# A change to a kernel

A Trainium2 kernel in raw Bass. Each change is traced through the code before it is run; then its result is given, and at the end why.

## The inputs

From the reference program:

~~~python
kernel_name = 'mk_decoder_postln_d1_seqx_r4_2cbf70'
~~~

The reference program's inputs, by name, type and shape:

~~~text
x: float32 [32, 256, 256]
ctx_1024: float32 [32, 77, 256]
L0_attn_time_decay: float32 [256]
L0_attn_time_first: float32 [256]
L0_attn_time_mix_k: float32 [1, 1, 256]
L0_attn_time_mix_v: float32 [1, 1, 256]
L0_attn_time_mix_r: float32 [1, 1, 256]
L0_attn_Wk: float32 [256, 256]
L0_attn_Wv: float32 [256, 256]
L0_attn_Wr: float32 [256, 256]
L0_attn_Wo: float32 [256, 256]
L0_xattn_Wq: float32 [256, 256]
L0_xattn_Wk: float32 [256, 256]
L0_xattn_Wv: float32 [256, 256]
L0_xattn_Wo: float32 [256, 256]
L0_xattn_q_norm_w: float32 [16]
L0_xattn_k_norm_w: float32 [16]
L0_ffn_w_gate: float32 [1024, 256]
L0_ffn_w_up: float32 [1024, 256]
L0_ffn_w_down: float32 [256, 1024]
~~~

## The kernel

This version passes the check below. Parts that the changes do not touch are left out, as marked.

~~~python
import math
from contextlib import ExitStack
import concourse.bass as bass
from concourse import mybir
BATCH, T, C = 32, 256, 256
S = 77
HEADS, DH = 16, 16
INNER = 1024
P = 128
J = T // P
G = C // P
HG = HEADS // G
FLAT = HG * S
NCH = -(-FLAT // P)
ROWS = [min(P, FLAT - P * n) for n in range(NCH)]
HEAD0 = [P * n // S for n in range(NCH)]
NHEAD = [(P * n + ROWS[n] - 1) // S - HEAD0[n] + 1 for n in range(NCH)]
VW = DH + 1
PAIRS = [((0, 0), (0, 1)), ((0, 2), (0, 3)), ((1, 0), (1, 1)), ((1, 2), (1, 3)), ((0, 4), (1, 4))]
NEG_INF = -1e38
PAIRS_A_LOOP = 2
MAGIC = 1.5 * 2.0 ** 23
E_MAX = 25.0
# ... lines 24 to 34 left out
def build(nc, x, xt, ctxt, vecs, wts, rope_q, rope_k, qnw, knw, wg, wu, wd, out):
    f32, bf16 = mybir.dt.float32, mybir.dt.bfloat16
    ALU, ACT, AX = mybir.AluOpType, mybir.ActivationFunctionType, mybir.AxisListType.X
    st = ExitStack()
    with st:
        def sb(name, shape, dt=f32):
            return st.enter_context(nc.sbuf_tensor(name, shape, dt))
        def sem(name):
            return st.enter_context(nc.semaphore(name))
        w_sb = sb("w_sb", [P, 8, G, C])
        WK, WV, WR, WO, XQ, XK, XV, XO = range(8)
        vec = sb("vec", [P, 5, G])
        wneg = sb("wneg", [P, G])
        ident = sb("ident", [P, P])
        identb = sb("identb", [P, P], bf16)
        ones = sb("ones", [P, P])
        half_pow = sb("half_pow", [P, J])
# ... lines 52 to 56 left out
        head_mask = sb("head_mask", [P, HG])
        neg_ind = sb("neg_ind", [P, G, FLAT], bf16)
        ones_blk = sb("ones_blk", [P, NCH, 3])
        ropeq = sb("ropeq", [P, 2, J, DH])
        ropek = sb("ropek", [S, 2, DH])
        nw = sb("nw", [P, 2, DH])
        nw_sw = sb("nw_sw", [P, 2, DH])
        qa_t = sb("qa_t", [P, J, HEADS, DH])
        qb_t = sb("qb_t", [P, J, HEADS, DH])
        ka_t = sb("ka_t", [S, HEADS, DH])
        kb_t = sb("kb_t", [S, HEADS, DH])
        wg_q = sb("wg_q", [P, G, INNER], bf16)
        wu_q = sb("wu_q", [P, G, INNER], bf16)
        wd_q = sb("wd_q", [P, INNER // P, C], bf16)
        wsum = sb("wsum", [P, 3])
        wmean = sb("wmean", [P, 3])
        winv = sb("winv", [P, 3])
        wd127 = sb("wd127", [P, 3])
# ... lines 75 to 77 left out
        x_tok = [sb(f"x_tok{i}", [P, J, C]) for i in range(2)]
        x_t = [sb(f"x_t{i}", [P, G, 1 + T]) for i in range(2)]
# ... lines 80 to 113 left out
        ctx_t = [sb(f"ctx_t{i}", [P, G, S]) for i in range(2)]
# ... lines 115 to 124 left out
        kb = sb("kb", [S, C])
        kab = sb("kab", [S, C])
        kr = sb("kr", [S, C])
# ... lines 128 to 130 left out
        v_blk = [sb(f"v_blk{i}", [P, G, NCH, 3 * VW]) for i in range(2)]
        x1_t = sb("x1_t", [P, G, T])
        qsq = sb("qsq", [P, J * C])
        q_sb = sb("q_sb", [P, J * C])
        qss = sb("qss", [P, J * HEADS])
        qms = sb("qms", [P, J * HEADS])
        qrs = sb("qrs", [P, J * HEADS])
        qln = sb("qln", [P, J * HEADS])
        qr0 = sb("qr0", [P, J * HEADS])
        qnt = [sb(f"qnt{i}", [P, J * HEADS]) for i in range(3)]
        qa = sb("qa", [P, J * C])
        qb = sb("qb", [P, J * C])
        qab = sb("qab", [P, J * C])
        qr = sb("qr", [P, J, C])
        q_t = [sb(f"q_t{i}", [P, G, T]) for i in range(2)]
        q_tb = [sb(f"q_tb{i}", [P, G, T], bf16) for i in range(2)]
        m_pad = sb("m_pad", [P, J, P], bf16)
        m_t = sb("m_t", [P, T], bf16)
        p_t = sb("p_t", [P, len(PAIRS), 2, T])
        rden = sb("rden", [P, J, HEADS])
        o_n = sb("o_n", [P, J, C])
# ... lines 152 to 158 left out
        x_int = sb("x_int", [P, J, C])
        xq_t = sb("xq_t", [P, G, T], bf16)
        gate_silu = sb("gate_silu", [P, 2, 512])
        hid = sb("hid", [P, J, INNER])
        hmax = sb("hmax", [P, J])
        hmax_up = sb("hmax_up", [P, J])
        hmax_clip = sb("hmax_clip", [P, J])
        hmax_rec = sb("hmax_rec", [P, J])
        hid_scale = sb("hid_scale", [P, J])
# ... lines 168 to 182 stand in the diff
        sums_ready = sem("sums_ready")
        x_loaded = [sem(f"x_loaded{i}") for i in range(2)]
        xt_loaded = [sem(f"xt_loaded{i}") for i in range(2)]
        ctx_loaded = [sem(f"ctx_loaded{i}") for i in range(2)]
        v_placed = [sem(f"v_placed{i}") for i in range(2)]
        stored = [sem(f"stored{i}") for i in range(2)]
# ... lines 189 to 210 left out
        veps_ready = [sem(f"veps_ready{i}") for i in range(3)]
# ... lines 212 to 264 left out
        def wait(eng, s, value):
            if not (isinstance(value, int) and value <= 0):
                eng.wait_ge(s, value)
        def lagged(m, p, lag):
            parity = (p - lag) % 2
# ... lines 270 to 281 stand in the diff
                    step(PAIRS_A_LOOP * n + i // 2, i % 2)
            for i in range(depth):
                step(LAST + i // 2, i % 2)
        block = st.enter_context(nc.Block())
        @block.sync
        def _(sp):
            x_v = x.rearrange("b (j p) c -> b p j c", p=P)
            xt_v = xt.rearrange("b (g p) t -> b p g t", p=P)
            ctx_v = ctxt.rearrange("b (g p) s -> b p g s", p=P)
            out_v = out.rearrange("b (j p) c -> b p j c", p=P)
            def load_x(b, p, m):
                if isinstance(b, int) and b < 2:
                    return
                wait(sp, x_ready[0], b - 1)
                sp.dma_start(x_t[p][:, :, 1:1 + T], xt_v[b]).then_inc(xt_loaded[p], 16)
                sp.dma_start(x_tok[p][:, :, :], x_v[b]).then_inc(x_loaded[p], 16)
            def load_context(b, p, m):
                if isinstance(b, int) and b < 2:
                    return
                wait(sp, kv_ready, b - 1)
                sp.dma_start(ctx_t[p][:, :, :], ctx_v[b]).then_inc(ctx_loaded[p], 16)
            def place_values(b, p, m):
                wait(sp, kcopy_ready, 3 * b + 3)
                wait(sp, o_ready, 2 * b - 2)
                for r, h, n, q, k in V_PIECES:
                    c0 = (h - HEAD0[n]) * VW
                    sp.dma_start(v_blk[p][q:q + k, :, n, c0:c0 + DH],
                                 v_sb[p][r:r + k, :].rearrange("s (g h d) -> s g h d", g=G, d=DH)[:, :, h, :]
                                 ).then_inc(v_placed[p], 16)
# ... lines 311 to 403 stand in the diff
                pool.tensor_tensor(out=ms[:, :], in0=src[:, :], in1=rms_eps[0:ms.shape[0], 0:ms.shape[1]], op=ALU.add
                                   ).then_inc(ms_ready, 1)
            def rms_newton(ms, r0, nt, rs, ln_ready, nt_ready, rs_ready, prev, b):
                wait(pool, ln_ready, 2 * b + 2)
                pool.tensor_tensor(out=nt[0][:, :], in0=r0[:, :], in1=r0[:, :], op=ALU.mult).then_inc(nt_ready, 1)
                pool.wait_ge(nt_ready, 3 * b + 1)
                pool.tensor_tensor(out=nt[1][:, :], in0=nt[0][:, :], in1=ms[:, :], op=ALU.mult).then_inc(nt_ready, 1)
                pool.wait_ge(nt_ready, 3 * b + 2)
                pool.tensor_tensor(out=nt[2][:, :], in0=newton_a[0:ms.shape[0], 0:ms.shape[1]], in1=nt[1][:, :],
                                   op=ALU.subtract).then_inc(nt_ready, 1)
                pool.wait_ge(nt_ready, 3 * b + 3)
                wait(pool, *prev)
                pool.tensor_tensor(out=rs[:, :], in0=nt[2][:, :], in1=r0[:, :], op=ALU.mult).then_inc(rs_ready, 1)
            def ln_scale(i, b):
                wait(pool, var_ready[i], b + 1)
                pool.tensor_tensor(out=mneg[i][:, :], in0=zeros[:, :], in1=mv[i][:, :, 0], op=ALU.subtract)
                pool.tensor_tensor(out=veps[i][:, :], in0=mv[i][:, :, 1], in1=ln_eps[:, :], op=ALU.add
                                   ).then_inc(veps_ready[i], 1)
                wait(pool, veps_ready[i], b + 1)
                wait(pool, x_ready[i], b)
                pool.tensor_tensor(out=rstd[i][:, :], in0=veps[i][:, :], in1=half_pow[:, 0:J], op=ALU.pow
                                   ).then_inc(rstd_ready[i], 1)
                wait(pool, rstd_ready[i], b + 1)
                pool.tensor_tensor(out=nmean[i][:, :], in0=mneg[i][:, :], in1=rstd[i][:, :], op=ALU.mult
                                   ).then_inc(nmean_ready[i], 1)
            def halves(t, k):
                return t.rearrange("p (h d) -> p h d", d=DH)[:, :, 8 * k:8 * k + 8]
            def q_rope(b):
                wait(pool, qcopy_ready, 2 * b + 2)
                qbt = qb_t[:, :, :, :].rearrange("p j h d -> p (j h d)")
                pool.tensor_tensor(out=qa[:, :], in0=q_sb[:, :], in1=qa_t[:, :, :, :].rearrange("p j h d -> p (j h d)"),
                                   op=ALU.mult)
                for k in range(2):
                    last = pool.tensor_tensor(out=halves(qb[:, :], k), in0=halves(q_sb[:, :], 1 - k),
                                              in1=halves(qbt, k), op=ALU.mult)
# ... lines 439 to 441 left out
                pool.tensor_tensor(out=qab[:, :], in0=qa[:, :], in1=qb[:, :], op=ALU.add).then_inc(qrope_ready, 1)
            def k_rope(b):
                wait(pool, kcopy_ready, 3 * b + 3)
                kbt = kb_t[:, :, :].rearrange("p h d -> p (h d)")
                pool.tensor_tensor(out=ka[:, :], in0=k_sb[:, :], in1=ka_t[:, :, :].rearrange("p h d -> p (h d)"), op=ALU.mult)
# ... lines 447 to 451 left out
                pool.tensor_tensor(out=kab[:, :], in0=ka[:, :], in1=kb[:, :], op=ALU.add).then_inc(krope_ready, 1)
            def k_scale(b):
# ... lines 454 to 456 left out
                pool.tensor_tensor(out=kr[:, :].rearrange("p (h d) -> p h d", d=DH),
                                   in0=kab[:, :].rearrange("p (h d) -> p h d", d=DH),
                                   in1=krs[:, :, None].broadcast_to([S, HEADS, DH]), op=ALU.mult).then_inc(krope_ready, 1)
            def k_blocks(b, p):
                wait(pool, kts_ready, b + 1)
                wait(pool, st_ready, 5 * b - 5)
                for dst in (k_blkb[p], k_blk[p]):
                    last = pool.tensor_tensor(out=dst[:, :, :].rearrange("p g (h s) -> p g h s", h=HG),
                                              in0=kt[:, :, None, :].broadcast_to([P, G, HG, S]),
                                              in1=head_mask[:, None, :, None].broadcast_to([P, G, HG, S]),
                                              op=ALU.mult)
# ... lines 468 to 476 left out
            def rwkv_dx(b, p, m):
                pool.wait_ge(xt_loaded[p], 16 * m + 16)
                wait(pool, mix_ready, 3 * b)
                pool.tensor_tensor(out=dx[:, :, :], in0=x_t[p][:, :, 1:1 + T], in1=x_t[p][:, :, 0:T], op=ALU.subtract
                                   ).then_inc(dx_ready, 1)
            def rwkv_den(b):
# ... lines 483 to 485 left out
                pool.tensor_tensor(out=den_cur[:, :, :], in0=e_cur[:, :, :], in1=bb[:, :, 0:T], op=ALU.add).then_inc(den_ready, 1)
            def rwkv_num(b):
# ... lines 488 to 490 left out
                pool.tensor_tensor(out=num[:, :, :], in0=cur_v[:, :, :], in1=aa[:, :, 0:T], op=ALU.add).then_inc(num_ready, 1)
            def body(s):
# ... lines 493 to 498 left out
                if s[1]: rwkv_den(s[1][0])
                if s[2]: q_newton(s[2][0])
                if s[2]: k_mean(s[2][0])
                if s[2]: k_rope(s[2][0])
                if s[2]: k_newton(s[2][0])
# ... lines 504 to 510 stand in the diff
            act.wait_ge(vec_loaded, 16)
# ... lines 512 to 518 stand in the diff
                sc.preload_act_table_set(name)
            def x1_transposed(b):
                act.wait_ge(x1t_ready, b + 1)
                sc.activation(flat(x1_t[:, :, :]), pr[:, :], ACT.Copy).then_inc(x1ts_ready, 1)
            def x2_integers(b):
                act.wait_ge(xqt_ready, b + 1)
                sc.activation(flat(xq_t[:, :, :]), pt[:, :], ACT.Identity, bias=magic_n[:, 0:1]).then_inc(xqts_ready, 1)
# ... lines 526 to 536 left out
            def q_copies(b):
                act.wait_ge(q_ready, b + 1)
                wait(act, qss_ready, b)
                sc.activation(qsq[:, :], pk[:, :], ACT.Square, scale=DH ** -0.5).then_inc(qcopy_ready, 1)
                wait(act, qrope_ready, 2 * b)
                sc.activation(q_sb[:, :], pk[:, :], ACT.Copy).then_inc(qcopy_ready, 1)
            def q_transposed(b, p):
                act.wait_ge(qt_ready, b + 1)
                wait(act, st_ready, 5 * b - 5)
                sc.activation(flat(q_t[p][:, :, :]), pr[:, :], ACT.Copy).then_inc(qts_ready, 1)
                sc.activation(flat(q_tb[p][:, :, :]), pr[:, :], ACT.Copy).then_inc(qtb_ready, 1)
            def context_copies(b, p, m):
                act.wait_ge(kv_ready, b + 1)
                wait(act, krope_ready, 3 * b)
                sc.activation(ksq[:, :], pk[0:S, 0:C], ACT.Square, scale=DH ** -0.5).then_inc(kcopy_ready, 1)
                sc.activation(k_sb[:, :], pk[0:S, 0:C], ACT.Copy).then_inc(kcopy_ready, 1)
                wait(act, v_placed[p], 16 * len(V_PIECES) * m)
                sc.activation(v_sb[p][:, :], pk[0:S, C:2 * C], ACT.Copy).then_inc(kcopy_ready, 1)
            def keys_transposed(b):
                act.wait_ge(kt_ready, b + 1)
                wait(act, kblk_ready, b)
                sc.activation(flat(kt[:, :, :]), pr[:, 0:G * S], ACT.Copy).then_inc(kts_ready, 1)
# ... lines 559 to 561 left out
            def weight(b, n):
                dst, src, scale = ((e_new, d_new, 1.0), (e_old, d_old, -1.0), (e_cur, d_cur, 1.0), (e_r, rneg, 1.0))[n]
                act.wait_ge(d_ready[n], b + 1)
                wait(act, rw_ready, b)
                sc.activation(dst[:, :, :], src[:, :, :], ACT.Exp, scale=scale).then_inc(e_ready[n], 1)
            def reciprocal(b):
                act.wait_ge(den2_ready, b + 1)
                sc.activation(ln_den[:, :, :], den[:, :, :], ACT.Ln, scale=2.0 ** -LN_SHIFT).then_inc(ln_ready, 1)
                act.wait_ge(ln_ready, b + 1)
                sc.activation(rec_den[:, :, :], ln_den[:, :, :], ACT.Exp, scale=-1.0, bias=ln_bias[:, 0:1]).then_inc(rec0_ready, 1)
# ... lines 572 to 574 left out
            def numerators(b, q):
# ... lines 576 to 579 left out
                sc.activation(flat(p_t[0:k, q, :, :]), pb[q % 2][0:k, :], ACT.Exp).then_inc(pt_ready, 1)
# ... lines 581 to 608 left out
            def attention_transposed(b):
                act.wait_ge(ot_ready, b + 1)
                sc.activation(flat(o_t[:, :, :]), pb0[:, :], ACT.Copy).then_inc(ots_ready, 1)
            def body(s):
# ... lines 613 to 615 left out
                if s[1]: reciprocal(s[1][0])
# ... lines 617 to 638 left out
                if s[2]: maxima_transposed(s[2][0])
                if s[3]: gate(s[3][0], 2)
                if s[3]: gate(s[3][0], 3)
                tables("natural_log_exp_and_others")
                if s[2]: numerators(s[2][0], 0)
                if s[1]: power_q(s[1][0])
# ... lines 645 to 659 stand in the diff
                        last = nc.tensor.transpose(dst[:, g * T + j * P:g * T + (j + 1) * P],
                                                   src[:, j, g * P:(g + 1) * P], ident[:, :])
                last.then_inc(ready, 1)
            def project(dst, src, w, ready):
                for j in range(J):
                    for g in range(G):
                        last = mm(dst[:, j * C:(j + 1) * C], src[:, g, j * P:(j + 1) * P], w_sb[:, w, g, :],
                                  start=g == 0, stop=g == G - 1)
                last.then_inc(ready, 1)
            def rwkv_in(b, n):
                w, dst = ((WK, pk), (WR, pr), (WV, pv))[n]
# ... lines 671 to 677 left out
                for o in range(G):
                    for g in range(G):
                        last = mm(dst[:, o * T:(o + 1) * T], w_sb[:, w, g, o * P:(o + 1) * P], mix[:, n, g, :],
                                  start=g == 0, stop=g == G - 1)
                last.then_inc(kvr_ready[n], 1)
            def rwkv_out(b):
                pe.wait_ge(rw_ready, b + 1)
                project(pv, rw, WO, wo_ready)
# ... lines 686 to 689 left out
            def queries(b):
                pe.wait_ge(x1ts_ready, b + 1)
                wait(pe, z_ready, b + 2 if b_next(b) else 0)
                project(pk, x1_t, XQ, q_ready)
# ... lines 694 to 696 left out
            def keys_values(b, p, m):
                pe.wait_ge(ctx_loaded[p], 16 * m + 16)
                pe.wait_ge(qcopy_ready, 2 * b + 2)
                for n, w in enumerate((XK, XV)):
# ... lines 701 to 726 left out
            def shifted(b, p, q):
# ... lines 728 to 731 left out
                for s, (g, n) in enumerate(PAIRS[q]):
                    cols = slice(n * P, n * P + ROWS[n])
                    dst = pb[q % 2][0:ROWS[n], s * T:(s + 1) * T]
# ... lines 735 to 779 left out
            def down(b, j):
# ... lines 781 to 785 left out
                for n in range(INNER // P):
                    last = mm(pg[:, 0:C], hq_t[:, j, n, :], wd_q[:, n, :], start=n == 0, stop=n == INNER // P - 1)
# ... lines 788 to 790 left out
            def body(s):
# ... lines 792 to 820 left out
                if s[3]: shifted(s[3][0], s[3][1], 1)
                if s[0]: rwkv_in(s[0][0], 0)
                if s[3]: shifted(s[3][0], s[3][1], 2)
                if s[3]: shifted(s[3][0], s[3][1], 3)
                if s[3]: shifted(s[3][0], s[3][1], 4)
                if s[2]: q_transpose(s[2][0])
# ... lines 827 to 867 stand in the diff
            def rwkv_mix(b, p, n):
                dve.wait_ge(dx_ready, b + 1)
                wait(dve, kvr_ready[n], b)
                for g in range(G):
                    last = v.scalar_tensor_tensor(out=mix[:, n, g, :], in0=dx[:, g, :],
                                                  scalar=vec[:, (0, 2, 1)[n], g:g + 1],
                                                  in1=x_t[p][:, g, 0:T], op0=ALU.mult, op1=ALU.add)
                last.then_inc(mix_ready, 1)
            def rwkv_max(b):
                dve.wait_ge(kvr_ready[0], b + 1)
                for g in range(G):
                    last = v.tensor_tensor_scan(pp[:, g, 1:1 + T], wneg[:, g:g + 1].broadcast_to([P, T]),
                                                pk[:, g * T:(g + 1) * T], NEG_INF, ALU.add, ALU.max)
                last.then_inc(pp_ready, 1)
            def rwkv_z(b):
                dve.wait_ge(pp_ready, b + 1)
                v.tensor_tensor(out=z[:, :, :], in0=pk[:, :].rearrange("p (g t) -> p g t", g=G), in1=pp[:, :, 0:T],
                                op=ALU.subtract).then_inc(z_ready, 1)
            def rwkv_exponent(b, n):
                dst, c, op, lim = ((d_new, 3, ALU.min, 0.0), (d_old, 3, ALU.max, 0.0), (d_cur, 4, ALU.min, E_MAX))[n]
# ... lines 888 to 891 left out
                for g in range(G):
                    last = v.tensor_scalar(dst[:, g, :], z[:, g, :], vec[:, c, g:g + 1], lim, ALU.add, op)
                last.then_inc(d_ready[n], 1)
            def rwkv_r(b):
                dve.wait_ge(kvr_ready[1], b + 1)
                wait(dve, e_ready[3], b)
                v.tensor_scalar(rneg[:, :, :], pr[:, :].rearrange("p (g t) -> p g t", g=G), -1.0, R_MAX, ALU.mult, ALU.min
                                ).then_inc(d_ready[3], 1)
            def rwkv_v(b):
                dve.wait_ge(e_ready[0], b + 1)
                dve.wait_ge(kvr_ready[2], b + 1)
                v.tensor_tensor(out=ev[:, :, :], in0=e_new[:, :, :], in1=pv[:, :].rearrange("p (g t) -> p g t", g=G),
                                op=ALU.mult).then_inc(ev_ready, 1)
            def rwkv_current(b):
# ... lines 906 to 908 left out
                v.tensor_tensor(out=cur_v[:, :, :], in0=e_cur[:, :, :], in1=pv[:, :].rearrange("p (g t) -> p g t", g=G),
                                op=ALU.mult).then_inc(cur_ready, 1)
# ... lines 911 to 924 left out
            def rwkv_den2(b):
                dve.wait_ge(e_ready[3], b + 1)
                dve.wait_ge(den_ready, b + 1)
                v.scalar_tensor_tensor(out=den[:, :, :], in0=e_r[:, :, :], scalar=1.0, in1=den_cur[:, :, :],
                                       op0=ALU.add, op1=ALU.mult).then_inc(den2_ready, 1)
            def rwkv_newton(b, n):
                if n == 0:
                    dve.wait_ge(rec0_ready, b + 1)
                    v.tensor_tensor(out=newton_t[:, :, :], in0=den[:, :, :], in1=rec_den[:, :, :], op=ALU.mult).then_inc(newton_ready, 1)
                elif n == 1:
                    dve.wait_ge(newton_ready, 2 * b + 1)
                    v.scalar_tensor_tensor(out=rec_neg[:, :, :], in0=newton_t[:, :, :], scalar=2.0, in1=rec_den[:, :, :],
                                           op0=ALU.subtract, op1=ALU.mult).then_inc(newton_ready, 1)
                else:
# ... lines 939 to 941 left out
                    v.scalar_tensor_tensor(out=rw[:, :, :], in0=rec_neg[:, :, :], scalar=-1.0, in1=num[:, :, :],
                                           op0=ALU.mult, op1=ALU.mult).then_inc(rw_ready, 1)
            def ffn_quantise(b, p, n):
# ... lines 945 to 951 left out
                elif n == 2:
# ... lines 953 to 956 left out
                    v.reciprocal(amax_rec[:, :], amax_clip[:, :]).then_inc(amax_ready, 1)
                elif n == 3:
                    dve.wait_ge(amax_ready, 4 * b + 3)
                    v.tensor_scalar(x_scale[:, :], amax_rec[:, :], 127.0, None, ALU.mult).then_inc(amax_ready, 1)
# ... lines 961 to 977 left out
            def ffn_scale(b, n):
                if n == 0:
                    dve.wait_ge(hmax_ready, 2 * b + 2)
                    v.tensor_tensor(out=hmax_up[:, :], in0=hmax[:, :], in1=up_scale[:, :], op=ALU.mult).then_inc(hscale_ready, 1)
# ... lines 982 to 984 left out
                elif n == 2:
                    dve.wait_ge(hscale_ready, 4 * b + 2)
                    v.tensor_scalar(down_scale[:, :], hmax_clip[:, :], wd127[:, 2:3], None, ALU.mult)
                    v.reciprocal(hmax_rec[:, :], hmax_clip[:, :]).then_inc(hscale_ready, 1)
                else:
                    dve.wait_ge(hscale_ready, 4 * b + 3)
                    wait(dve, hu_ready, 2 * b)
                    v.scalar_tensor_tensor(out=hid_scale[:, :], in0=hmax_rec[:, :], scalar=127.0, in1=up_scale[:, :],
                                           op0=ALU.mult, op1=ALU.mult).then_inc(hscale_ready, 1)
            def ffn_residual(b, j, p):
                dve.wait_ge(down_ready, 2 * b + j + 1)
                wait(dve, x_ready[2], b)
                v.scalar_tensor_tensor(out=raw[2][:, j, :], in0=pg[:, 0:C], scalar=down_scale[:, j:j + 1], in1=x2[p][:, j, :],
                                       op0=ALU.mult, op1=ALU.add).then_inc(raw_ready[2], 1)
            def rwkv_residual(b, p, m):
                dve.wait_ge(wo_ready, b + 1)
                dve.wait_ge(x_loaded[p], 16 * m + 16)
                wait(dve, x_ready[0], b)
                v.tensor_tensor(out=raw[0][:, :, :].rearrange("p j c -> p (j c)"), in0=pv[:, :],
                                in1=x_tok[p][:, :, :].rearrange("p j c -> p (j c)"), op=ALU.add).then_inc(raw_ready[0], 1)
# ... lines 1005 to 1012 left out
            def q_scaled(b):
# ... lines 1014 to 1016 left out
                v.tensor_tensor(out=qr[:, :, :].rearrange("p j (h d) -> p (j h) d", d=DH),
                                in0=qab[:, :].rearrange("p (h d) -> p h d", d=DH),
                                in1=qrs[:, :, None].broadcast_to([P, J * HEADS, DH]), op=ALU.mult).then_inc(qr_ready, 1)
            def maxima(b, n):
# ... lines 1021 to 1023 left out
                v.tensor_reduce(out=m_pad[:, j, h0:h0 + 4],
                                in_=pb[1 - n % 2][:, 0:4 * S].rearrange("p (h s) -> p h s", s=S),
                                axis=AX, op=ALU.max).then_inc(max_ready, 1)
            def normalise(b, j):
                dve.wait_ge(o_ready, 2 * b + j + 1)
                o_v = pb[j][:, 0:HEADS * VW].rearrange("p (h w) -> p h w", w=VW)
                v.reciprocal(rden[:, j, :], o_v[:, :, DH]).then_inc(rden_ready, 1)
                dve.wait_ge(rden_ready, 2 * b + j + 1)
                v.tensor_tensor(out=o_n[:, j, :].rearrange("p (h d) -> p h d", d=DH), in0=o_v[:, :, 0:DH],
                                in1=rden[:, j, :, None].broadcast_to([P, HEADS, DH]), op=ALU.mult).then_inc(on_ready, 1)
            def attention_residual(b, p):
                dve.wait_ge(xo_ready, b + 1)
                wait(dve, x_ready[1], b)
                v.tensor_tensor(out=raw[1][:, :, :].rearrange("p j c -> p (j c)"), in0=pb1[:, :],
                                in1=x1[p][:, :, :].rearrange("p j c -> p (j c)"), op=ALU.add).then_inc(raw_ready[1], 1)
            def body(s):
# ... lines 1040 to 1085 left out
                if s[4]: ffn_hidden_max(s[4][0], 0)
                if s[5]: ln_aggregate(2, s[5][0])
                if s[2]: q_squares(s[2][0])
                if s[4]: ffn_gate(s[4][0], 2)
                if s[0]: rwkv_mix(s[0][0], s[0][1], 0)
                if s[2]: k_squares(s[2][0])
# ... lines 1092 to 1098 stand in the diff
    from concourse.bass_utils import run_bass_kernel_spmd
    a = {k: np.asarray(v) for k, v in inputs.items()}
    def rope(rows, theta, scale):
        freqs = theta ** (-np.arange(0, DH, 2, dtype=np.float32) / DH)
        ang = np.arange(rows, dtype=np.float32)[:, None] * freqs[None, :].astype(np.float32)
        cos, sin = np.cos(ang), np.sin(ang)
        return (np.stack([np.concatenate([cos, cos], 1), np.concatenate([-sin, sin], 1)]) * scale).astype(np.float32)
    xattn = [f"L0_xattn_{n}" for n in ("Wq", "Wk", "Wv", "Wo")]
    arrays = {
# ... lines 1108 to 1110 left out
        "vecs": np.ascontiguousarray(np.stack(
            [a[f"L0_attn_{n}"].reshape(G, P) for n in ("time_mix_k", "time_mix_v", "time_mix_r", "time_decay", "time_first")]
        ).transpose(2, 0, 1)),
        "wts": np.stack([np.ascontiguousarray(a[n].T) for n in
                         [f"L0_attn_{n}" for n in ("Wk", "Wv", "Wr", "Wo")] + xattn]),
        "rope_q": rope(T, 32.0, DH ** -0.5),
        "rope_k": rope(S, 1000.0, 1.0),
# ... lines 1118 to 1125 left out
    args.append(nc.dram_tensor("out", (BATCH, T, C), mybir.dt.float32, kind="ExternalOutput").ap())
# ... lines 1127 to 1129 left out
~~~

## The check

Each version is built for the chip and then run in the instruction-level simulator with its race detector on. The run must end, and the outputs must be finite and agree with the reference within bounds. A version can fail by a data race, a semaphore race, a deadlock, NaN or inf, wrong values, a read of memory that it has not written, or a refusal by the build. The simulator fills memory that was never written with NaN and refuses most reads of bytes that still belong to an earlier tile.

## Change 1, to the kernel above

~~~diff
--- before.py
+++ after.py
@@ -168,15 +168,19 @@
         down_scale = sb("down_scale", [P, J])
         hid_int = sb("hid_int", [P, J, INNER])
         hq_t = sb("hq_t", [P, 2, 8, P], bf16)
-        stage = hid[:, :, :].rearrange("p j n -> p (j n)")
-        stage2 = hid_int[:, :, :].rearrange("p j n -> p (j n)")
+        stages = [hid[:, :, :].rearrange("p j n -> p (j n)"), hid_int[:, :, :].rearrange("p j n -> p (j n)"),
+                  p_t[:, 0:4, :, :].rearrange("p q s t -> p (q s t)")]
         pk, pv, pr, pb0, pb1, pg, pu, pt = [st.enter_context(nc.psum_tensor(n, [P, 512], f32))
                                             for n in ("pk", "pv", "pr", "pb0", "pb1", "pg", "pu", "pt")]
         pb = [pb0, pb1]
         vec_loaded = sem("vec_loaded")
         w_loaded = sem("w_loaded")
-        stage_loaded = sem("stage_loaded")
+        rwkv_w_loaded = sem("rwkv_w_loaded")
+        rope_loaded = sem("rope_loaded")
+        stage_loaded = [sem(f"stage_loaded{i}") for i in range(3)]
         pool_setup = sem("pool_setup")
+        consts_ready = sem("consts_ready")
+        tables_ready = sem("tables_ready")
         dve_setup = sem("dve_setup")
         round_ready = sem("round_ready")
         act_setup = sem("act_setup")
@@ -270,12 +274,13 @@
             before = (p - lag - parity) // 2
             return 2 * m + (p - lag), parity, m + before
         LAST = BATCH // 2
-        def schedule(eng, body, depth):
+        def schedule(eng, body, depth, warm):
             def step(m, p):
                 body([lagged(m, p, lag) if not isinstance(m, int) or 0 <= 2 * m + p - lag < BATCH else None
                       for lag in range(depth + 1)])
             first = (depth + 2 + 2 * PAIRS_A_LOOP - 1) // (2 * PAIRS_A_LOOP) * PAIRS_A_LOOP
             for i in range(2 * first):
+                warm(i)
                 step(i // 2, i % 2)
             with eng.Fori(first // PAIRS_A_LOOP, LAST // PAIRS_A_LOOP) as n:
                 for i in range(2 * PAIRS_A_LOOP):
@@ -311,93 +316,111 @@
             def store(b, p, m):
                 wait(sp, x_ready[2], b + 1)
                 sp.dma_start(out_v[b], outb[p][:, :, :]).then_inc(stored[p], 16)
-            sp.dma_start(vec[:, :, :], vecs).then_inc(vec_loaded, 16)
-            for i in range(2):
+            def load_weight(n, ready):
+                sp.dma_start(w_sb[:, n, :, :], wts[n].rearrange("(g p) o -> p g o", p=P)).then_inc(ready, 16)
+            def load_inputs(i):
                 sp.dma_start(x_t[i][:, :, 1:1 + T], xt_v[i]).then_inc(xt_loaded[i], 16)
                 sp.dma_start(x_tok[i][:, :, :], x_v[i]).then_inc(x_loaded[i], 16)
                 sp.dma_start(ctx_t[i][:, :, :], ctx_v[i]).then_inc(ctx_loaded[i], 16)
-            for n in range(8):
-                sp.dma_start(w_sb[:, n, :, :], wts[n].rearrange("(g p) o -> p g o", p=P)).then_inc(w_loaded, 16)
-            sp.dma_start(ropeq[:, :, :, :], rope_q.rearrange("n (j p) d -> p n j d", p=P)).then_inc(w_loaded, 16)
-            sp.dma_start(ropek[:, :, :], rope_k.rearrange("n s d -> s n d")).then_inc(w_loaded, 16)
+            sp.dma_start(vec[:, :, :], vecs).then_inc(vec_loaded, 16)
+            sp.dma_start(x_t[0][:, :, 1:1 + T], xt_v[0]).then_inc(xt_loaded[0], 16)
+            for n in (WK, WR, WV):
+                load_weight(n, rwkv_w_loaded)
+            sp.dma_start(x_tok[0][:, :, :], x_v[0]).then_inc(x_loaded[0], 16)
+            sp.dma_start(ctx_t[0][:, :, :], ctx_v[0]).then_inc(ctx_loaded[0], 16)
+            for n in (WO, XQ, XK, XV, XO):
+                load_weight(n, w_loaded)
+            load_inputs(1)
+            sp.dma_start(ropeq[:, :, :, :], rope_q.rearrange("n (j p) d -> p n j d", p=P)).then_inc(rope_loaded, 16)
+            sp.dma_start(ropek[:, :, :], rope_k.rearrange("n s d -> s n d")).then_inc(rope_loaded, 16)
             for n, w in enumerate((qnw, knw)):
-                sp.dma_start(nw[:, n, :], w[None, :].broadcast_to([P, DH])).then_inc(w_loaded, 16)
+                sp.dma_start(nw[:, n, :], w[None, :].broadcast_to([P, DH])).then_inc(rope_loaded, 16)
                 for k in range(2):
                     sp.dma_start(nw_sw[:, n, 8 * k:8 * k + 8],
-                                 w[None, 8 - 8 * k:16 - 8 * k].broadcast_to([P, 8])).then_inc(w_loaded, 16)
+                                 w[None, 8 - 8 * k:16 - 8 * k].broadcast_to([P, 8])).then_inc(rope_loaded, 16)
             for n, (w, t) in enumerate(((wg, G), (wu, G), (wd, INNER // P))):
-                if n:
-                    sp.wait_ge(dve_setup, 4 * n)
-                sp.dma_start(hid[:, :, :].rearrange("p j n -> p (j n)").rearrange("p (t n) -> p t n", t=t),
-                             w.rearrange("(t p) n -> p t n", p=P)).then_inc(stage_loaded, 16)
-            sp.wait_ge(pool_setup, 4)
+                sp.dma_start(stages[n].rearrange("p (t n) -> p t n", t=t),
+                             w.rearrange("(t p) n -> p t n", p=P)).then_inc(stage_loaded[n], 16)
+            def warm(i):
+                if i == 2:
+                    sp.wait_ge(pool_setup, 4)
             def body(s):
                 if s[6]: store(*s[6])
                 if s[0]: load_x(*s[0])
                 if s[2]: place_values(*s[2])
                 if s[0]: load_context(*s[0])
-            schedule(sp, body, 6)
+            schedule(sp, body, 6, warm)
             for p in range(2):
                 sp.wait_ge(stored[p], 16 * LAST)
         @block.gpsimd
         def _(pool):
             for p in range(2):
-                pool.memset(v_blk[p][:, :, :, :], 0.0)
                 pool.memset(x_t[p][:, :, 0:1], 0.0)
-            pool.memset(ones_blk[:, :, :], 1.0)
             pool.memset(pp[:, :, 0:1], NEG_INF)
             pool.memset(aa[:, :, 0:1], 0.0)
             pool.memset(bb[:, :, 0:1], 0.0)
-            pool.memset(m_pad[:, :, :], 0.0)
-            pool.memset(ones[:, :], 1.0)
-            pool.memset(ident[:, :], 0.0)
-            pool.memset(identb[:, :], 0.0)
-            pool.memset(neg_ind[:, :, :], 0.0)
             pool.memset(magic_p[:, :], MAGIC)
             pool.memset(magic_n[:, :], -MAGIC)
             pool.memset(ln_bias[:, :], -LN_SHIFT * math.log(2.0))
-            pool.memset(head_mask[:, :], 1.0).then_inc(pool_setup, 1)
-            pool.wait_ge(pool_setup, 1)
-            pool.affine_select(out=head_mask[:, :], in_=head_mask[:, :], compare_op=ALU.is_ge, fill=0.0,
-                               base=0, pattern=[[-DH, HG]], channel_multiplier=1)
-            for n in range(NCH):
-                pool.affine_select(out=ones_blk[:, n, :], in_=ones_blk[:, n, :], compare_op=ALU.is_ge, fill=0.0,
-                                   base=P * n - S * HEAD0[n], pattern=[[-S, 3]], channel_multiplier=1)
-            for m in (ident, identb):
-                pool.affine_select(out=m[:, :], in_=m[:, :], compare_op=ALU.not_equal, fill=1.0,
-                                   base=0, pattern=[[-1, P]], channel_multiplier=1)
-            pool.affine_select(out=neg_ind[:, :, :].rearrange("p g (h s) -> p g h s", h=HG),
-                               in_=neg_ind[:, :, :].rearrange("p g (h s) -> p g h s", h=HG),
-                               compare_op=ALU.not_equal, fill=-1.0, base=0,
-                               pattern=[[-HG, G], [-1, HG], [0, S]], channel_multiplier=1).then_inc(pool_setup, 1)
-            pool.wait_ge(pool_setup, 2)
-            pool.affine_select(out=head_mask[:, :], in_=head_mask[:, :], compare_op=ALU.is_ge, fill=0.0,
-                               base=DH - 1, pattern=[[DH, HG]], channel_multiplier=-1)
-            for n in range(NCH):
-                pool.affine_select(out=ones_blk[:, n, :], in_=ones_blk[:, n, :], compare_op=ALU.is_ge, fill=0.0,
-                                   base=S * HEAD0[n] + S - 1 - P * n, pattern=[[S, 3]], channel_multiplier=-1)
             pool.memset(ln_eps[:, :], LN_EPS)
             pool.memset(zeros[:, :], 0.0)
             pool.memset(rms_eps[:, :], RMS_EPS)
             pool.memset(newton_a[:, :], 1.5 * 2.0 ** (1 / 3))
             pool.memset(newton_bias[:, :], -math.log(2.0) / 3)
-            pool.memset(half_pow[:, :], -0.5).then_inc(pool_setup, 1)
-            pool.wait_ge(pool_setup, 3)
-            for p in range(2):
-                for g in range(G):
-                    last = pool.tensor_copy(v_blk[p][:, g, :, :].rearrange("p n (l w) -> p n l w", w=VW)[:, :, :, DH],
-                                            ones_blk[:, :, :])
-            last.then_inc(pool_setup, 1)
-            pool.wait_ge(w_loaded, 16 * 16)
-            for j in range(J):
-                for h in range(HEADS):
-                    pool.tensor_tensor(out=qa_t[:, j, h, :], in0=ropeq[:, 0, j, :], in1=nw[:, 0, :], op=ALU.mult)
-                    pool.tensor_tensor(out=qb_t[:, j, h, :], in0=ropeq[:, 1, j, :], in1=nw_sw[:, 0, :], op=ALU.mult)
-            for h in range(HEADS):
-                pool.tensor_tensor(out=ka_t[:, h, :], in0=ropek[:, 0, :], in1=nw[0:S, 1, :], op=ALU.mult)
-                last = pool.tensor_tensor(out=kb_t[:, h, :], in0=ropek[:, 1, :], in1=nw_sw[0:S, 1, :], op=ALU.mult)
-            last.then_inc(pool_setup, 1)
-            pool.wait_ge(pool_setup, 5)
+            pool.memset(half_pow[:, :], -0.5).then_inc(consts_ready, 1)
+            pool.wait_ge(consts_ready, 1)
+            def matrices():
+                pool.memset(ones[:, :], 1.0)
+                pool.memset(ident[:, :], 0.0)
+                pool.memset(identb[:, :], 0.0)
+                for p in range(2):
+                    pool.memset(v_blk[p][:, :, :, :], 0.0)
+                pool.memset(ones_blk[:, :, :], 1.0)
+                pool.memset(m_pad[:, :, :], 0.0)
+                pool.memset(neg_ind[:, :, :], 0.0)
+                pool.memset(head_mask[:, :], 1.0).then_inc(pool_setup, 1)
+                pool.wait_ge(pool_setup, 1)
+                pool.affine_select(out=head_mask[:, :], in_=head_mask[:, :], compare_op=ALU.is_ge, fill=0.0,
+                                   base=0, pattern=[[-DH, HG]], channel_multiplier=1)
+                for n in range(NCH):
+                    pool.affine_select(out=ones_blk[:, n, :], in_=ones_blk[:, n, :], compare_op=ALU.is_ge, fill=0.0,
+                                       base=P * n - S * HEAD0[n], pattern=[[-S, 3]], channel_multiplier=1)
+                for m in (ident, identb):
+                    pool.affine_select(out=m[:, :], in_=m[:, :], compare_op=ALU.not_equal, fill=1.0,
+                                       base=0, pattern=[[-1, P]], channel_multiplier=1)
+                pool.affine_select(out=neg_ind[:, :, :].rearrange("p g (h s) -> p g h s", h=HG),
+                                   in_=neg_ind[:, :, :].rearrange("p g (h s) -> p g h s", h=HG),
+                                   compare_op=ALU.not_equal, fill=-1.0, base=0,
+                                   pattern=[[-HG, G], [-1, HG], [0, S]], channel_multiplier=1).then_inc(pool_setup, 1)
+                pool.wait_ge(pool_setup, 2)
+                pool.affine_select(out=head_mask[:, :], in_=head_mask[:, :], compare_op=ALU.is_ge, fill=0.0,
+                                   base=DH - 1, pattern=[[DH, HG]], channel_multiplier=-1)
+                for n in range(NCH):
+                    last = pool.affine_select(out=ones_blk[:, n, :], in_=ones_blk[:, n, :], compare_op=ALU.is_ge,
+                                              fill=0.0, base=S * HEAD0[n] + S - 1 - P * n, pattern=[[S, 3]],
+                                              channel_multiplier=-1)
+                last.then_inc(pool_setup, 1)
+                pool.wait_ge(pool_setup, 3)
+                for p in range(2):
+                    for g in range(G):
+                        last = pool.tensor_copy(v_blk[p][:, g, :, :].rearrange("p n (l w) -> p n l w", w=VW)[:, :, :, DH],
+                                                ones_blk[:, :, :])
+                last.then_inc(pool_setup, 1)
+            def rope_tables():
+                pool.wait_ge(rope_loaded, 16 * 8)
+                for j in range(J):
+                    for n, dst, w in ((0, qa_t, nw), (1, qb_t, nw_sw)):
+                        pool.tensor_tensor(out=dst[:, j, :, :], in0=ropeq[:, n, j, None, :].broadcast_to([P, HEADS, DH]),
+                                           in1=w[:, 0, None, :].broadcast_to([P, HEADS, DH]), op=ALU.mult)
+                for n, dst, w in ((0, ka_t, nw), (1, kb_t, nw_sw)):
+                    last = pool.tensor_tensor(out=dst[:, :, :], in0=ropek[:, n, None, :].broadcast_to([S, HEADS, DH]),
+                                              in1=w[0:S, 1, None, :].broadcast_to([S, HEADS, DH]), op=ALU.mult)
+                last.then_inc(tables_ready, 1)
+                pool.wait_ge(tables_ready, 1)
+            def warm(i):
+                if i == 1:
+                    matrices()
+                    rope_tables()
             def rms_mean(src, ms, src_ready, ms_ready, ln_ready, b):
                 wait(pool, src_ready, b + 1)
                 wait(pool, ln_ready, 2 * b)
@@ -504,7 +527,7 @@
                 if s[2]: k_scale(s[2][0])
                 if s[1]: rwkv_num(s[1][0])
                 if s[2]: k_blocks(s[2][0], s[2][1])
-            schedule(pool, body, 5)
+            schedule(pool, body, 5, warm)
         @block.scalar
         def _(act):
             sc = nc.scalar
@@ -512,7 +535,7 @@
             sc.activation(vec[:, 3, :], vec[:, 3, :], ACT.Exp).then_inc(act_setup, 1)
             act.wait_ge(act_setup, 1)
             sc.activation(wneg[:, :], vec[:, 3, :], ACT.Copy, scale=-1.0).then_inc(act_setup, 1)
-            act.wait_ge(pool_setup, 5)
+            act.wait_ge(consts_ready, 1)
             def flat(t):
                 return t.rearrange("p a b -> p (a b)")
             def tables(name):
@@ -645,15 +668,20 @@
                 if s[2]: numerators(s[2][0], 1)
                 if s[2]: numerators(s[2][0], 2)
                 if s[0]: weight(s[0][0], 3)
-            schedule(act, body, 5)
+            schedule(act, body, 5, lambda i: None)
         @block.tensor
         def _(pe):
             mm = nc.tensor.matmul
-            pe.wait_ge(pool_setup, 5)
-            for n in range(3):
-                pe.wait_ge(dve_setup, 1 + 4 * n)
-                mm(pt[:, n:n + 1], ones[:, :], wsum[:, n:n + 1], start=True, stop=True).then_inc(sums_ready, 1)
-            pe.wait_ge(dve_setup, 13)
+            pe.wait_ge(rwkv_w_loaded, 16 * 3)
+            def warm(i):
+                if i == 1:
+                    pe.wait_ge(pool_setup, 4)
+                    pe.wait_ge(w_loaded, 16 * 5)
+                if i == 2:
+                    pe.wait_ge(dve_setup, 1)
+                    mm(pt[:, 0:3], ones[:, :], wsum[:, :], start=True, stop=True).then_inc(sums_ready, 1)
+                if i == 4:
+                    pe.wait_ge(dve_setup, 6)
             def transposes(dst, src, ready):
                 for g in range(G):
                     for j in range(J):
@@ -827,41 +855,52 @@
                 if s[3]: attend(s[3][0], s[3][1], s[3][2], 0)
                 if s[3]: attend(s[3][0], s[3][1], s[3][2], 1)
                 if s[2]: keys_transpose(s[2][0])
-            schedule(pe, body, 5)
+            schedule(pe, body, 5, warm)
         @block.vector
         def _(dve):
             v = nc.vector
-            for n, dst in enumerate((wg_q, wu_q, wd_q)):
-                flat = dst[:, :, :].rearrange("p t n -> p (t n)")
-                dve.wait_ge(stage_loaded, 16 * n + 16)
-                v.tensor_reduce(out=wsum[:, n:n + 1], in_=stage, axis=AX, op=ALU.add,
-                                apply_absolute_value=True).then_inc(dve_setup, 1)
-                dve.wait_ge(sums_ready, n + 1)
-                v.tensor_scalar(wmean[:, n:n + 1], pt[:, n:n + 1], 1.0 / (C * INNER), 1e-5, ALU.mult, ALU.max
+            dve.wait_ge(act_setup, 2)
+            dve.wait_ge(consts_ready, 1)
+            def weight_sums():
+                for n in range(3):
+                    dve.wait_ge(stage_loaded[n], 16)
+                    last = v.tensor_reduce(out=wsum[:, n:n + 1], in_=stages[n], axis=AX, op=ALU.add,
+                                           apply_absolute_value=True)
+                last.then_inc(dve_setup, 1)
+            def weight_scales():
+                dve.wait_ge(sums_ready, 1)
+                v.tensor_scalar(wmean[:, :], pt[:, 0:3], 1.0 / (C * INNER), 1e-5, ALU.mult, ALU.max).then_inc(dve_setup, 1)
+                dve.wait_ge(dve_setup, 2)
+                v.tensor_scalar(wd127[:, :], wmean[:, :], 1.0 / 127.0, None, ALU.mult)
+                v.reciprocal(winv[:, :], wmean[:, :]).then_inc(dve_setup, 1)
+                dve.wait_ge(dve_setup, 3)
+            def weight_integers(n, k):
+                v.tensor_scalar(stages[n], stages[n], winv[:, n:n + 1], MAGIC, ALU.mult, ALU.add).then_inc(round_ready, 1)
+                dve.wait_ge(round_ready, 2 * k + 1)
+                v.tensor_scalar(stages[n], stages[n], MAGIC, 1.0, ALU.subtract, ALU.min).then_inc(round_ready, 1)
+                dve.wait_ge(round_ready, 2 * k + 2)
+                v.tensor_scalar((wg_q, wu_q, wd_q)[n][:, :, :].rearrange("p t n -> p (t n)"), stages[n], -1.0, None, ALU.max
                                 ).then_inc(dve_setup, 1)
-                dve.wait_ge(dve_setup, 4 * n + 2)
-                v.tensor_scalar(wd127[:, n:n + 1], wmean[:, n:n + 1], 1.0 / 127.0, None, ALU.mult)
-                v.reciprocal(winv[:, n:n + 1], wmean[:, n:n + 1]).then_inc(dve_setup, 1)
-                dve.wait_ge(dve_setup, 4 * n + 3)
-                v.tensor_scalar(stage2, stage, winv[:, n:n + 1], MAGIC, ALU.mult, ALU.add
-                                ).then_inc(dve_setup, 1)
-                dve.wait_ge(dve_setup, 4 * n + 4)
-                v.tensor_scalar(stage2, stage2, MAGIC, 1.0, ALU.subtract, ALU.min).then_inc(round_ready, 1)
-                dve.wait_ge(round_ready, n + 1)
-                last = v.tensor_scalar(flat, stage2, -1.0, None, ALU.max)
-            last.then_inc(dve_setup, 1)
-            dve.wait_ge(dve_setup, 13)
-            dve.wait_ge(act_setup, 2)
-            dve.wait_ge(pool_setup, 5)
+            def warm(i):
+                if i == 1:
+                    weight_sums()
+                if i == 2:
+                    weight_scales()
+                    weight_integers(2, 0)
+                if i == 3:
+                    weight_integers(1, 1)
+                    weight_integers(0, 2)
+                if i == 4:
+                    dve.wait_ge(dve_setup, 6)
             def ln_stats(i, b):
+                wait(dve, veps_ready[i], b)
                 wait(dve, raw_ready[i], (2 * b + 2) if i == 2 else b + 1)
                 for j in range(J):
                     last = v.bn_stats(stats[i][:, j, :], raw[i][:, j, :])
                 last.then_inc(stats_ready[i], 1)
             def ln_aggregate(i, b):
-                dve.wait_ge(dve_setup, 13)
+                dve.wait_ge(consts_ready, 1)
                 dve.wait_ge(stats_ready[i], b + 1)
-                wait(dve, veps_ready[i], b)
                 for j in range(J):
                     last = v.bn_aggr(mv[i][:, j, :], stats[i][:, j, :])
                 last.then_inc(var_ready[i], 1)
@@ -1092,7 +1131,7 @@
                 if s[1]: rwkv_v(s[1][0])
                 if s[0]: rwkv_mix(s[0][0], s[0][1], 1)
                 if s[4]: ffn_gate(s[4][0], 3)
-            schedule(dve, body, 5)
+            schedule(dve, body, 5, warm)
 def kernel(**inputs):
     import numpy as np
     import concourse.bacc as bacc
~~~

### Trace

1. The hunks, in order.
   - Declarations: `stages` = hid, hid_int and `p_t[:, 0:4]`; new semaphores `rwkv_w_loaded`, `rope_loaded`, `stage_loaded[3]`, `consts_ready`, `tables_ready`.
   - `schedule` gains `warm(i)`, called before each peeled step.
   - SP: loads are reordered and counted on more semaphores; `pool_setup` is waited for at i == 2.
   - Pool: constants first; matrices and rope tables at i == 1; rope tables built with broadcasts.
   - ACT: waits for `consts_ready`.
   - PE: waits split over i = 0, 1, 2, 4; one three-column sum into pt.
   - DVE: weight work spread over i = 1, 2, 3; the `veps_ready` wait moves from `ln_aggregate` to `ln_stats`.

2. Trip counts. For depth 5, `first` = (5+2+4-1)//4*2 = 4; for depth 6, 11//4*2 = 4. Eight peeled steps run on every engine, so every warm index up to 4 is reached. The loop covers n = 2 to 7, then the tail. At peeled step i only lags 0 to i are not None. No warm work repeats in the loop.

3. DMA counts. `rwkv_w_loaded`: WK, WR, WV, 3*16 = 48, awaited as `16 * 3`. `w_loaded`: five weights, awaited as `16 * 5`. `rope_loaded`: ropeq, ropek, then two passes of one nw and two nw_sw, 2 + 6 = 8, awaited as `16 * 8`. Each `stage_loaded[n]` gets 16. Every wait is for the full total, so no partial count can satisfy it.

4. Stage shapes. hid: 2*1024 = 2048 columns, viewed as t = 2 by 1024. p_t[:, 0:4]: 4*2*256 = 2048, viewed as t = 8 by 256, matching wd. The slice is contiguous within a partition. No new SBUF tensor is added.

5. Does PE use a weight or matrix too early? At step 0 only lag 0 work runs; the printed one is `rwkv_in`, which reads `w_sb` at WK, WR, WV, covered by 48. Step 1 first runs `pe.wait_ge(pool_setup, 4)` and the 80 wait, covering ident, identb, ones, neg_ind and WO to XO. Some of the PE body is left out, but rwkv output and the transposes need data from later lags.

6. Pool counts. `pool_setup` goes 1 (memsets), 2 (first selects), 3 (second selects), 4 (v_blk copies), with a wait between dependent stages. head_mask's second select is issued before the `last` that increments to 3; each Q7 core takes its share in order and the instruction completes only when all cores are done. The constants are followed by `pool.wait_ge(consts_ready, 1)`. Rope tables end with a wait for `tables_ready`, before `q_rope` at lag 2. The broadcast operands have shapes [128,16,16] and [77,16,16], equal to the outputs, and are SBUF only, legal on Pool.

7. DVE no longer waits for `pool_setup`. It reads x_t column 0 and the pp initials: both memset before `consts_ready`, which DVE awaits at the start. Is that ordered? `maxima` reads pb scores produced by PE after its step 1 wait for `pool_setup` 4; the PE increment carries the order on. ACT biases magic_n, ln_bias, newton_bias are also before `consts_ready`.

8. SP and v_blk. `place_values` is at lag 2, first at i = 2, right after `warm(2)` waits for 4. The DMA cannot meet the memset or the ones column copy.

9. Weight chain. `dve_setup`: sums 1, wmean 2, winv 3, integers 4, 5, 6. PE awaits 1 at i = 2, then writes pt[:, 0:3] with ones [128,128] and wsum [128,3]; DVE awaits `sums_ready` 1. `round_ready` values for k = 0, 1, 2 are 1,2; 3,4; 5,6, and each wait 2k+1, 2k+2 matches. The first op reads winv after the wait for 3. In-place operands overlap exactly, not partially, so two-port mode does no harm. The arithmetic per element is unchanged.

10. p_t as stage 2. `numerators` on ACT at its step 2 writes p_t for b = 0. Can it overtake `weight_integers(2, 0)`? Its input comes from `shifted`, which subtracts maxima, and these come from DVE `maxima` for b = 0. DVE cannot be in that at step 0 or 1: q_squares is lag 2, so q, scores and maxima follow `warm(2)` on the strict FIFO queue. The last read of p_t is issued ahead of them, so the chain closes. hid and hid_int are rewritten only from ffn data: `ffn_gate` is lag 4 on DVE, after `warm(3)`.

11. pt. Could another access meet the sum matmul or the DVE read of pt? The printed reader `x2_integers` needs x_int, made by DVE well after `warm(2)`. A transposed maximum, if it uses pt, needs `maxima`, also after. No printed early-lag work uses pt; rwkv uses pk, pr, pv. The bank is free.

12. wg_q, wu_q, wd_q. PE waits for 6 at i == 4. If gate matmuls began at PE step 3, they would need xq_t, which derives from DVE ffn work; ACT's gate at lag 3 pairs with PE one lag later, as numerators (2) and shifted (3) do. The lag of PE's gate is not printed.

13. Deadlock? DVE `warm(2)` waits for PE `warm(2)`, which waits for DVE `warm(1)` and PE steps 0 and 1. A cycle would need PE step 1 to await DVE step 2. The printed lags align: mix at s[0] on DVE feeds rwkv_in at s[0] on PE, q_squares s[2] and q_transpose s[2]. PE `warm(1)` awaits Pool `warm(1)`, preceded by Pool step 0, where the only printed lag 0 kind of work, `rwkv_dx`, needs DMA and `mix_ready` 0. PE `warm(4)` awaits 6, reached at DVE `warm(3)`, before DVE step 3 body. No cycle is seen.

14. `veps_ready` move. mv is overwritten by `bn_aggr` of b after veps of b-1 has read it. `ln_stats` of b precedes `ln_aggregate` of b on DVE by `stats_ready[i]` b+1, so the guard still stands earlier in the queue. mneg is issued before veps on Pool, whose increment therefore follows it. Could the earlier wait hang? Pool's veps of b-1 needs `var_ready[i]` b, made by the aggregate of b-1, which must already be issued since `stats[i]` is single. Pool's queue in between is partly left out, but the gap is about one step.

15. Forecast. Counts, shapes and first writes agree. The riskiest new access is staging wd in p_t against `numerators`; it is closed by DVE issuing `weight_integers(2, 0)` in `warm(2)` ahead of every maximum that numerators depend on. What remains is a hang from unprinted body order, which no printed line supports. A pass is expected.

Verdict before the run: it passes the check (chance of passing: 83 in 100).

### Result

The version passed the check. It also gave the right result on a Trainium2 chip.

## Why change 1 passed

A near version deadlocked:

~~~text
DeadlockException: Deadlock detected!
simulate(): machine quiescent with 43 timeline(s) still parked — deadlock:
  core 0 I-1593: parked on SemWait { wait: SyncWait { sync_type: semaphore, id: 145, ant_name: Some("den2_ready"), wait_mode: sem_ge_imm, wait_value: Some(1), wait_reg: None }, receive_overhead_ns: 8 }
  core 0 I-3052: parked on SemWait { wait: SyncWait { sync_type: semaphore, id: 149, ant_name: Some("rw_ready"), wait_mode: sem_ge_imm, wait_value: Some(1), wait_reg: None }, receive_overhead_ns: 29 }
[cut]
~~~

From that version to this one:

~~~diff
--- before.py
+++ after.py
@@ -875,9 +875,9 @@
                 v.reciprocal(winv[:, :], wmean[:, :]).then_inc(dve_setup, 1)
                 dve.wait_ge(dve_setup, 3)
-            def weight_integers(n):
+            def weight_integers(n, k):
                 v.tensor_scalar(stages[n], stages[n], winv[:, n:n + 1], MAGIC, ALU.mult, ALU.add).then_inc(round_ready, 1)
-                dve.wait_ge(round_ready, 2 * n + 1)
+                dve.wait_ge(round_ready, 2 * k + 1)
                 v.tensor_scalar(stages[n], stages[n], MAGIC, 1.0, ALU.subtract, ALU.min).then_inc(round_ready, 1)
-                dve.wait_ge(round_ready, 2 * n + 2)
+                dve.wait_ge(round_ready, 2 * k + 2)
                 v.tensor_scalar((wg_q, wu_q, wd_q)[n][:, :, :].rearrange("p t n -> p (t n)"), stages[n], -1.0, None, ALU.max
                                 ).then_inc(dve_setup, 1)
@@ -887,8 +887,8 @@
                 if i == 2:
                     weight_scales()
-                    weight_integers(2)
+                    weight_integers(2, 0)
                 if i == 3:
-                    weight_integers(1)
-                    weight_integers(0)
+                    weight_integers(1, 1)
+                    weight_integers(0, 2)
                 if i == 4:
                     dve.wait_ge(dve_setup, 6)
~~~

The change reorders the weight staging: `weight_integers(2, 0)` runs in `warm(2)`, then `weight_integers(1, 1)` and `weight_integers(0, 2)` in `warm(3)`. All calls share `round_ready`, each adding 2, so the waits must follow call order. `dve.wait_ge(round_ready, 2 * k + 1)` and `2 * k + 2` do that: k = 0, 1, 2 ask for 1 and 2, 3 and 4, 5 and 6, each value supplied by the instruction just issued.

The near version computed the target from the weight index. Its first call, `weight_integers(2)`, raised the count to 1 and asked for 2 * 2 + 1 = 5. Only DVE increments `round_ready`, and its next increment stands behind that wait in the same queue, so DVE stopped for good. This rule comes from the code.

The message names victims, not this wait. `den2_ready` is raised by `rwkv_den2` and `rw_ready` by `rwkv_newton`, both on DVE; they are parked at 1, likely ACT's `reciprocal` and PE's `rwkv_out` for the first batch. Both increments likely stand behind the stuck wait, though their calls in the DVE body are not printed, and the `round_ready` entry would be in the cut part.

The other new risk, staging `wd` in `p_t`, does no harm: as far as the printed lags show, `warm(2)` is issued before the scores that `numerators` needs can exist.

The trace in hindsight. The forecast was right. Step 9 decided it: it recounted `round_ready` as 1,2; 3,4; 5,6 and `dve_setup` as 1 to 6; the `round_ready` count is where the near version broke.

Step 13 says "The printed lags align"; false as a general statement, since `numerators` runs at `s[2]` on ACT and `shifted` at `s[3]` on PE, as step 12 itself noted. The pairs it listed do align.

Steps 5, 10, 11, 12 and 13 rest partly on left-out body lines; step 14's single `stats` buffer is a declaration not printed. The pass settles, for the simulator run, the doubts over PE's gate lag, early users of `pt`, and a cycle through `warm(2)`. The correct chip result is reported separately.

To carry over. When calls that share one counting semaphore are reordered, recompute each wait from its place in call order, not from the index of the data it handles; a same-queue wait for a value that only later instructions supply never ends.
